# A change to a kernel

A Trainium2 kernel in Tile. Each change is traced through the code before it is run; then its result is given, and at the end why.

## The inputs

From the reference program:

~~~python
kernel_name = 'mk_prb_d1_jaxref_r8_73d949'
_drawn_inputs = setup_inputs
def setup_inputs(seed: int=0):
    np.random.seed(seed)
    _w = jnp.asarray
    def _L0_attn_setup():
        import jax, jax.numpy as jnp
        import numpy as np
        from math import sqrt
        ROPE_BASE = 6000.0
        def _rope_tables(seq_len, rope_dim, dtype):
            inv_freq = 1.0 / ROPE_BASE ** (jnp.arange(0, rope_dim, 2, dtype=jnp.float32) / rope_dim)
            t = jnp.arange(seq_len, dtype=jnp.float32)
            freqs = jnp.outer(t, inv_freq)
            emb = jnp.concatenate([freqs, freqs], axis=-1)
            return (jnp.cos(emb).astype(dtype), jnp.sin(emb).astype(dtype))
        def _rotate_half(x):
            x1, x2 = jnp.split(x, 2, axis=-1)
            return jnp.concatenate([-x2, x1], axis=-1)
        key = jax.random.key(seed)
        k1, k2, k3 = jax.random.split(key, 3)
        B, S, D = (2, 256, 128)
        H, DK = (16, 64)
        x = jax.random.normal(k1, (B, S, D), dtype=jnp.float32)
        W_qkv = jax.random.normal(k2, (3, H, DK, D), dtype=jnp.float32) * 0.02
        W_o = jax.random.normal(k3, (D, H * DK), dtype=jnp.float32) * 0.02
        return {'x': x, 'W_qkv': W_qkv, 'W_o': W_o}
    _L0_attn_in = _L0_attn_setup()
    def _L0_ffn_setup():
        import jax, jax.numpy as jnp
        import numpy as np
        TOP_K = 2
        key = jax.random.key(seed)
        ks = jax.random.split(key, 5)
        B, T, D, F, E = (2, 256, 128, 512, 8)
        x = jax.random.normal(ks[0], (B, T, D), dtype=jnp.float32)
        router_w = jax.random.normal(ks[1], (D, E + 1), dtype=jnp.float32) * 0.02
        router_b = jax.random.normal(ks[2], (E + 1,), dtype=jnp.float32) * 0.02
        w1 = jax.random.normal(ks[3], (E, D, F), dtype=jnp.float32) * 0.02
        w2 = jax.random.normal(ks[4], (E, F, D), dtype=jnp.float32) * 0.02
        return {'x': x, 'router_w': router_w, 'router_b': router_b, 'w1': w1, 'w2': w2}
    _L0_ffn_in = _L0_ffn_setup()
    _d = {'L0_attn_x': _L0_attn_in['x'], 'L0_attn_W_qkv': _L0_attn_in['W_qkv'], 'L0_attn_W_o': _L0_attn_in['W_o'], 'L0_ffn_router_w': _L0_ffn_in['router_w'], 'L0_ffn_router_b': _L0_ffn_in['router_b'], 'L0_ffn_w1': _L0_ffn_in['w1'], 'L0_ffn_w2': _L0_ffn_in['w2']}
    _x0 = _d['L0_attn_x']
    _d['L0_attn_x'] = jax.random.normal(jax.random.fold_in(jax.random.key(seed), 1), (32, 256, 128), dtype=_x0.dtype)
    del _x0
    return _d
def setup_inputs(seed=0):
    import zlib
    import numpy as np
    out = dict(_drawn_inputs(seed))
    spreads = {}
    factors = {'L0_ffn_router_b': 4.64,
     'L0_ffn_w1': 5.693,
     'L0_ffn_w2': 5.602,
     'L0_attn_W_qkv': 2.808,
     'L0_attn_W_o': 2.831}
    for name, (base, spread) in spreads.items():
        noise = np.random.default_rng([zlib.crc32(name.encode()), seed]).standard_normal(out[name].shape)
        drawn = base * np.exp(spread * noise) if base else spread * noise
        out[name] = jnp.asarray(drawn.astype(out[name].dtype))
    for name, factor in factors.items():
        out[name] = (out[name] * factor).astype(out[name].dtype)
    return out
~~~

## The kernel

This version passes the check below. Lines that stand in the diff are not repeated here, as marked.

~~~python
import math
from contextlib import ExitStack
import numpy as np
import concourse.bass as bass
import concourse.tile as tile
from concourse import mybir
from concourse.masks import make_identity
from concourse._compat import with_exitstack
F32 = mybir.dt.float32
F32R = mybir.dt.float32r
BF16 = mybir.dt.bfloat16
I32 = mybir.dt.int32
U32 = mybir.dt.uint32
AF = mybir.ActivationFunctionType
ALU = mybir.AluOpType
AX = mybir.AxisListType
PSUM = bass.MemoryType.PSUM
DRAM = bass.MemoryType.DRAM
P = 128
SEQ = 256
D = 128
H = 16
DK = 64
FF = 512
E = 8
E1 = 9
GT = 512
BLK = 512
BIG = 1.0e30
ROPE_BASE = 6000.0
def n_blocks(ntok):
    return 2 * ntok // BLK + E
@with_exitstack
def tile_attention_moe(
    ctx: ExitStack,
    tc: tile.TileContext,
    x: bass.AP,
    wqk: bass.AP,
    wv: bass.AP,
    wo: bass.AP,
    rw: bass.AP,
    rb: bass.AP,
    w1: bass.AP,
    w2: bass.AP,
    rope: bass.AP,
    mask: bass.AP,
    tri: bass.AP,
    iota: bass.AP,
    out: bass.AP,
):
    nc = tc.nc
    NB_, S_, D_ = x.shape
    NTOK = NB_ * S_
    NT = NTOK // P
    NG = NTOK // GT
    NBLK = n_blocks(NTOK)
    NSLOT = NBLK * BLK
    NJ = NTOK // BLK
    xf = x.rearrange("b s d -> (b s) d")
    of = out.rearrange("b s d -> (b s) d")
    def grp(ap, g):
        return ap[g * GT : (g + 1) * GT, :].rearrange("(n p) d -> p n d", p=P)
    dram = ctx.enter_context(tc.tile_pool(name="dram", bufs=1, space=DRAM))
    dr3 = ctx.enter_context(tc.tile_pool(name="dr3", bufs=3, space=DRAM))
    cp = ctx.enter_context(tc.tile_pool(name="cp", bufs=1))
    p1 = ctx.enter_context(tc.tile_pool(name="p1", bufs=1))
    p2 = ctx.enter_context(tc.tile_pool(name="p2", bufs=2))
    p3 = ctx.enter_context(tc.tile_pool(name="p3", bufs=3))
    p4 = ctx.enter_context(tc.tile_pool(name="p4", bufs=4))
    p6 = ctx.enter_context(tc.tile_pool(name="p6", bufs=6))
    psA = ctx.enter_context(tc.tile_pool(name="psA", bufs=2, space=PSUM))
    psS = ctx.enter_context(tc.tile_pool(name="psS", bufs=2, space=PSUM))
    psT = ctx.enter_context(tc.tile_pool(name="psT", bufs=2, space=PSUM))
    psO = ctx.enter_context(tc.tile_pool(name="psO", bufs=1, space=PSUM))
    psY = ctx.enter_context(tc.tile_pool(name="psY", bufs=1, space=PSUM))
    xnd = dram.tile([NTOK, D], F32, name="xnd")
    xnt = dram.tile([NG, P, 2, GT], F32, name="xnt")
    accd = dram.tile([NTOK, D], F32, name="accd")
# ... lines 79 to 92 stand in the diff
        nc.scalar.copy(hi, src)
        nc.vector.tensor_tensor(out=lo, in0=src, in1=hi.bitcast(F32), op=ALU.subtract)
    def mm3(ps, ah, al, bh, bl, first=True, last=True):
        nc.tensor.matmul(ps, ah, bh, start=first, stop=False)
        nc.tensor.matmul(ps, ah, bl, start=False, stop=False)
        nc.tensor.matmul(ps, al, bh, start=False, stop=last)
    NQK = 2 * 2 * 4 * P
    wqk_h = cp.tile([P, NQK], F32R, name="wqk_h")
    wqk_l = cp.tile([P, NQK], F32R, name="wqk_l")
    wv_h = cp.tile([P, H * DK], F32R, name="wv_h")
    wv_l = cp.tile([P, H * DK], F32R, name="wv_l")
    wo_h = cp.tile([P, 8, P], F32R, name="wo_h")
# ... lines 105 to 119 stand in the diff
        nc.vector.memset(rwt, 0.0)
# ... lines 121 to 127 stand in the diff
    iota_sb = cp.tile([P, NIO], F32, name="iota_sb")
    def route_constants():
        trit = p2.tile([P, P], F32, tag="trit", name="trit", bufs=1)
        nc.sync.dma_start(trit, tri)
        nc.vector.tensor_copy(tri_sb, trit)
        nc.vector.memset(ones_sb, 1.0)
        nc.sync.dma_start(iota_sb, iota)
    io_e = iota_sb[:, 0:E1]
    io_blk = iota_sb[:, 16 : 16 + NBLK]
# ... lines 137 to 159 stand in the diff
    def after(n, f):
        later.setdefault(now[0] + n, []).append(f)
    def run_later():
        for f in later.pop(now[0], []):
            f()
    def flush_later():
# ... lines 166 to 179 stand in the diff
        return xn
    def turn_x(g, xn):
        ps = psA.tile([P, GT], F32, tag="psA", name="ps_xt")
        for i in range(4):
            nc.tensor.transpose(ps[:, i * P : (i + 1) * P], xn[:, i, :], ident)
        hl = p2.tile([P, 2, GT], F32R, tag="xhl", name="xhl")
        split(hl[:, 0, :], hl[:, 1, :], ps)
        nc.sync.dma_start(xnt[g], hl.bitcast(F32))
        return hl
    def logits(g, hl):
        pl = psA.tile([P, 4, 128], F32, tag="psA", name="ps_lg")
        for i in range(4):
            mm3(pl[:, i, 0:16], hl[:, 0, i * P : (i + 1) * P], hl[:, 1, i * P : (i + 1) * P], rw_h, rw_l)
        nc.vector.tensor_tensor(
# ... lines 194 to 211 stand in the diff
            xs = []
            for k in range(2):
                wh, wl = wcols(q, k)
                ps = psA.tile([P, 2, SEQ], F32, tag="psA", name="ps_x")
                mm3(ps, wh, wl, hl[:, 0, :], hl[:, 1, :])
                a = p2.tile([P, 2, SEQ], F32, tag=f"ma{k}", name="ma", bufs=1)
                b = p2.tile([P, 2, SEQ], F32, tag=f"mb{k}", name="mb", bufs=1)
                nc.vector.tensor_tensor(out=a, in0=ps, in1=cosb, op=ALU.mult)
                nc.vector.tensor_tensor(out=b, in0=ps, in1=sinb, op=ALU.mult)
                xs.append((a, b))
            (x1c, x1s), (x2c, x2s) = xs
            v = lambda t: t[:, q, :].rearrange("p (a b) -> p a b", a=2)
            nc.gpsimd.tensor_tensor(out=v(st["r1"]), in0=x1c, in1=x2s, op=ALU.subtract)
            nc.gpsimd.tensor_tensor(out=v(st["r2"]), in0=x2c, in1=x1s, op=ALU.add)
        def keep(q):
            hl = st["hl"]
            for k in range(2):
                wh, wl = wcols(q, 2 + k)
                ps = psA.tile([P, GT], F32, tag="psA", name="ps_n")
                mm3(ps, wh, wl, hl[:, 0, :], hl[:, 1, :])
                nc.scalar.copy(st["n"][:, k, q, :], ps)
        def bounce():
            dq = st["dq"]
            f = lambda t: t.rearrange("p a b -> p (a b)")
            dv = dq.rearrange("h r a b -> h r (a b)")
            nc.sync.dma_start(dv[:, 0:16, :], f(st["r1"]))
            nc.sync.dma_start(dv[:, 16:32, :], f(st["r2"]))
            for k in range(2):
                nc.sync.dma_start(dv[4 * k : 4 * k + 4, 32:64, :], f(st["n"][:, k]))
            qk = [p6.tile([P, 2, GT], F32, tag="qk", name="qk") for _ in range(4)]
            src = dq.rearrange("(j w) r a b -> (w r) j a b", w=2)
            for j in range(4):
                nc.sync.dma_start(qk[j], src[:, j])
            st["qk"] = qk
            st["v"] = p2.tile([P, 4, 8 * DK], F32, tag="v", name="v")
        def val(i):
            hl = st["hl"]
            ps = psA.tile([P, 8 * DK], F32, tag="psA", name="ps_v")
            c = slice(hq * 8 * DK, (hq + 1) * 8 * DK)
            t = slice(i * P, (i + 1) * P)
            mm3(ps, hl[:, 0, t], hl[:, 1, t], wv_h[:, c], wv_l[:, c])
            nc.scalar.copy(st["v"][:, i, :], ps)
        steps = [
            lambda: (load(), rot(0)), lambda: rot(1), lambda: keep(0), lambda: (keep(1), bounce()),
            lambda: val(0), lambda: val(1), lambda: val(2), lambda: val(3),
        ]
        return st, steps
    ysum = {}
    class Step:
        pass
    def scores(p):
        qk, t0 = p.st["qk"][p.j], p.b * SEQ
        s = [psS.tile([P, 384], F32, tag="psS", name="ps_s") for _ in range(2)]
        for c in range(2):
            for w in range(2):
                r = slice(w * DK, (w + 1) * DK)
                o = s[w][:, 0:P] if c == 0 else s[w][:, P:384]
                nc.tensor.matmul(
                    o, qk[r, 0, t0 + c * P : t0 + (c + 1) * P], qk[r, 1, t0 : t0 + (c + 1) * P],
                    start=True, stop=True,
                )
        nm = p4.tile([P, 4], F32, tag="nm", name="nm")
        p.sm = p4.tile([P, 4], F32, tag="sm", name="sm")
        p.pr = []
        for w in range(2):
            e = p6.tile([P, 384], F32, tag="pr", name="pr")
            p.pr.append(e)
            for c in range(2):
                q = slice(0, P) if c == 0 else slice(P, 384)
                k = slice(2 * w + c, 2 * w + c + 1)
                nc.vector.tensor_tensor_reduce(
                    out=s[w][:, q], in0=s[w][:, q], in1=mask_sb[:, q], scale=-0.125, scalar=3.0e38,
                    op0=ALU.add, op1=ALU.min, accum_out=nm[:, k],
                )
                nc.scalar.activation(e[:, q], s[w][:, q], AF.Exp, bias=nm[:, k], scale=-1.0, accum_out=p.sm[:, k])
    def flip(p):
        rs = p4.tile([P, 4], F32, tag="rs", name="rs")
        nc.vector.reciprocal(rs, p.sm)
        p.et = []
        for w in range(2):
            e = p.pr[w]
            for c in range(2):
                q = slice(0, P) if c == 0 else slice(P, 384)
                nc.vector.tensor_scalar(
                    out=e[:, q], in0=e[:, q], scalar1=rs[:, 2 * w + c : 2 * w + c + 1], scalar2=None, op0=ALU.mult
                )
            pt = psT.tile([P, 384], F32, tag="psT", name="ps_t")
            for c in range(3):
                nc.tensor.transpose(pt[:, c * P : (c + 1) * P], e[:, c * P : (c + 1) * P], ident)
            et = p4.tile([P, 384], F32, tag="et", name="et")
            nc.scalar.copy(et, pt)
            p.et.append(et)
    def mix_in(p):
        st, j, b, t0 = p.st, p.j, p.b, p.b * SEQ
        if b == 0:
            st["o"] = psO.tile([P, GT], F32, tag="psO", name="ps_o")
        po, v = st["o"], st["v"]
        for w in range(2):
            et = p.et[w]
            oo = po[w * DK : (w + 1) * DK, t0 : t0 + SEQ]
            hc = (2 * j + w) * DK
            nc.tensor.matmul(oo, v[:, 2 * b, hc : hc + DK], et[:, 0:SEQ], start=True, stop=False)
            nc.tensor.matmul(oo[:, P:], v[:, 2 * b + 1, hc : hc + DK], et[:, SEQ:], start=False, stop=True)
        if b == 1:
            oh = p2.tile([P, GT], F32R, tag="oh", name="oh")
            ol = p2.tile([P, GT], F32R, tag="ol", name="ol")
            split(oh, ol, po)
            after(1, lambda: project(p.g, p.hq * 4 + j, oh, ol))
    def project(g, c, oh, ol):
        if c == 0:
            ysum[g] = psY.tile([P, GT], F32, tag="psY", name="ps_y")
        mm3(ysum[g], wo_h[:, c, :], wo_l[:, c, :], oh, ol, first=c == 0, last=c == 7)
        if c == 7:
            ys = p2.tile([P, GT], F32, tag="ys", name="ys")
            nc.scalar.copy(ys, ysum.pop(g))
            after(1, lambda: finish(g, ys))
    def finish(g, ys):
        ps = psA.tile([P, 4, P], F32, tag="psA", name="ps_at")
        for i in range(4):
            nc.tensor.transpose(ps[:, i, :], ys[:, i * P : (i + 1) * P], ident)
        xt = p3.tile([P, 4, D], F32, tag="xt", name="xt")
        nc.sync.dma_start(xt, grp(xf, g))
        nc.vector.tensor_tensor(out=xt, in0=xt, in1=ps, op=ALU.add)
        nc.sync.dma_start(grp(accd, g), xt)
    gate = cp.tile([P, NT, 2], F32, name="gate")
    gid = cp.tile([P, NT], F32, name="gid")
# ... lines 338 to 351 stand in the diff
            nc.sync.dma_start(t[:, 0, :], w1[e])
            nc.sync.dma_start(t[:, 1, :], w2[e])
            hl = p2.tile([P, 2, 2, FF], F32R, tag="wt", name="ehl")
# ... lines 355 to 449 stand in the diff
            if i == 0:
                box["xn"] = p2.tile([P, 4, D], F32, tag="xn", name="xn")
                nc.sync.dma_start(box["xn"], grp(xnd, g))
            t = g * 4 + i
            for c in range(2):
                ins = nc.gpsimd.indirect_dma_start(
                    out=xg[:, :], out_offset=bass.IndirectOffsetOnAxis(ap=slot[:, c, t : t + 1], axis=0),
                    in_=box["xn"][:, i, :], in_offset=None,
                )
                tc.declare_no_dep(ins.ins, group="scatter", reason="every row of xg is written once")
                tc.add_to_no_dep_group("scatter", ins.ins)
                tc.keep_in_program_order(ins)
        return [lambda i=i: one(i) for i in range(4)]
    def moe():
        wts, xbs, hls, hhs, pys = {}, {}, {}, {}, {}
        def fetch(j):
            wt = p2.tile([P, 2, 2, FF], F32R, tag=("wt", "wt", "v")[j % 3], name="wt")
            wts[j] = wt
            nc.gpsimd.indirect_dma_start(
                out=wt.bitcast(F32).rearrange("p a b c -> p (a b c)"), out_offset=None, in_=wsc[:, :],
                in_offset=bass.IndirectOffsetOnAxis(ap=bidx[:, j : j + 1], axis=0),
            )
        def fetch_x(j):
            xb = p2.tile([P, 4, D], F32, tag="xb", name="xb")
            nc.sync.dma_start(xb, xg[j * BLK : (j + 1) * BLK, :].rearrange("(n p) d -> p n d", p=P))
            xbs[j] = xb
        def turn(j):
            xb = xbs.pop(j)
            ps = psT.tile([P, BLK], F32, tag="psT", name="ps_xb")
            for i in range(4):
                nc.tensor.transpose(ps[:, i * P : (i + 1) * P], xb[:, i, :], ident)
            hl = p2.tile([P, 2, BLK], F32R, tag="xhl", name="xbl")
            split(hl[:, 0], hl[:, 1], ps)
            hls[j] = hl
        def front(j, f):
            wt, hl = wts[j], hls[j]
            fc = slice(f * P, (f + 1) * P)
            pool, tag = ((psA, "psA"), (psS, "psS"))[f % 2]
            ph = pool.tile([P, BLK], F32, tag=tag, name="ps_h")
            mm3(ph, wt[:, 0, 0, fc], wt[:, 1, 0, fc], hl[:, 0, :], hl[:, 1, :])
            hg = p2.tile([P, BLK], F32, tag="hg", name="hg")
            nc.scalar.activation(hg, ph, AF.Gelu)
            hh = p6.tile([P, 2, BLK], F32R, tag="qk", name="hh")
            nc.vector.tensor_copy(hh[:, 0], hg)
            nc.vector.tensor_tensor(out=hh[:, 1], in0=hg, in1=hh[:, 0].bitcast(F32), op=ALU.subtract)
            hhs[j, f] = hh
        def back(j, f):
            wt, hh = wts[j], hhs.pop((j, f))
            fc = slice(f * P, (f + 1) * P)
            if f == 0:
                pool, tag = ((psY, "psY"), (psO, "psO"))[j % 2]
                pys[j] = pool.tile([P, BLK], F32, tag=tag, name="ps_my")
            mm3(pys[j], wt[:, 0, 1, fc], wt[:, 1, 1, fc], hh[:, 0], hh[:, 1], first=f == 0, last=f == 3)
            if f == 3:
                ys = p2.tile([P, BLK], F32, tag="ys", name="mys")
                nc.scalar.copy(ys, pys.pop(j))
                pys[j] = ys
        def store(j):
            ys = pys.pop(j)
            pt = psT.tile([P, 4, P], F32, tag="psT", name="ps_yt")
            for i in range(4):
                nc.tensor.transpose(pt[:, i, :], ys[:, i * P : (i + 1) * P], ident)
            yt = p2.tile([P, 4, D], F32, tag="oh", name="yt")
            nc.scalar.copy(yt, pt)
            nc.sync.dma_start(yg[j * BLK : (j + 1) * BLK, :].rearrange("(n p) d -> p n d", p=P), yt)
        LAG = 3
        for j in range(min(3, NBLK)):
            fetch(j)
        fetch_x(0)
        fetch_x(1)
        turn(0)
        for i in range(4 * NBLK + LAG + 3):
            j, f = divmod(i, 4)
            if j < NBLK:
                if f == 1 and j + 2 < NBLK:
                    fetch_x(j + 2)
                if f == 1 and j + 1 < NBLK:
                    turn(j + 1)
                front(j, f)
            k = i - LAG
            if 0 <= k < 4 * NBLK:
                back(*divmod(k, 4))
                if k % 4 == 3 and k // 4 + 3 < NBLK:
                    fetch(k // 4 + 3)
            k -= 2
            if k >= 0 and k % 4 == 3:
                store(k // 4)
    def combine_steps(g):
        box = {}
        def one(i):
            if i == 0:
                box["xn"] = p2.tile([P, 4, D], F32, tag="xn", name="xn")
                nc.sync.dma_start(box["xn"], grp(xnd, g))
                box["ac"] = p3.tile([P, 4, D], F32, tag="xt", name="xt")
                nc.sync.dma_start(box["ac"], grp(accd, g))
                box["y"] = [p2.tile([P, 4, D], F32, tag=("xb", "hg")[c], name="yy") for c in range(2)]
            yy = box["y"]
            t = g * 4 + i
            for c in range(2):
                ins = nc.gpsimd.indirect_dma_start(
                    out=yy[c][:, i, :], out_offset=None, in_=yg[:, :],
                    in_offset=bass.IndirectOffsetOnAxis(ap=gslot[:, c, t : t + 1], axis=0),
                )
        def add(i):
            xn, ac, yy = box["xn"], box["ac"], box["y"]
            t = g * 4 + i
            for src, gt in ((xn, gid[:, t : t + 1]), (yy[0], gate[:, t, 0:1]), (yy[1], gate[:, t, 1:2])):
                nc.vector.scalar_tensor_tensor(
                    out=ac[:, i, :], in0=src[:, i, :], scalar=gt, in1=ac[:, i, :], op0=ALU.mult, op1=ALU.add
                )
            if i == 3:
# ... lines 561 to 578 stand in the diff
            for b in range(2):
                p = Step()
# ... lines 581 to 587 stand in the diff
            hl = turn_x(g, xn)
            after(2, lambda: logits(g, hl))
        after(2, second)
    def tick(i):
        if i < NF:
            p = flow[i]
            p.st = sts[p.u]
            scores(p)
        if todo:
            todo.pop(0)()
        if 0 <= i - 2 < NF:
            mix_in(flow[i - 2])
        run_later()
# ... lines 601 to 611 stand in the diff
        late += fetches
        lgrp += [g] * 4
        addq += adds
    nlate, nadd = 0, 0
    LAGC = 6
    for i in range(NF + 2):
        u, k = divmod(i, 8)
        if i == MID:
            flush_later()
            while early:
                f = early.pop(0)
# ... lines 623 to 630 stand in the diff
                f = early.pop(0)
                if f:
                    f()
        else:
            if nlate < len(late) and i >= 16 * (lgrp[nlate] + 1) + 8:
                late[nlate]()
                nlate += 1
            if nlate - nadd > LAGC:
                addq[nadd]()
                nadd += 1
        now[0] = i
        tick(i)
    flush_later()
    while nadd < len(addq):
        if nlate < len(late):
            late[nlate]()
            nlate += 1
        addq[nadd]()
        nadd += 1
_INS = ["x", "wqk", "wv", "wo", "rw", "rb", "w1", "w2", "rope", "mask", "tri", "iota"]
def constants(ntok):
    inv = (1.0 / np.float32(ROPE_BASE) ** (np.arange(0, 32, 2, dtype=np.float32) / np.float32(32))).astype(np.float32)
    ang = np.outer(np.arange(SEQ, dtype=np.float32), inv).astype(np.float32)
    rope = np.stack([np.cos(ang), np.sin(ang)]).astype(np.float32)
    rope = np.ascontiguousarray(np.tile(rope.transpose(2, 0, 1), (8, 1, 1)))
    dm = np.triu(np.full((P, P), -BIG, np.float32), 1)
    mask = np.concatenate([dm, np.zeros((P, P), np.float32), dm], axis=1)
    tri = np.triu(np.ones((P, P), np.float32), 1)
    nblk, nj = n_blocks(ntok), ntok // BLK
    row = np.zeros(16 + nblk + nj + 65, np.float32)
    row[:E1] = np.arange(E1)
    row[16 : 16 + nblk] = np.arange(nblk)
    row[16 + nblk : 16 + nblk + nj] = np.arange(nj) * BLK
    row[16 + nblk + nj : -1] = np.tril(np.ones((E, E), np.float32), -1).ravel()
    iota = np.tile(row, (P, 1)).astype(np.float32)
    iota[:, -1] = np.arange(P)
    return {"rope": rope, "mask": mask, "tri": tri, "iota": iota}
def layout(L0_attn_x, L0_attn_W_qkv, L0_attn_W_o, L0_ffn_router_w, L0_ffn_router_b, L0_ffn_w1, L0_ffn_w2):
    w = np.asarray(L0_attn_W_qkv)
# ... lines 670 to 676 stand in the diff
    d = {
        "x": L0_attn_x, "wqk": wqk, "wv": wv, "wo": wo, "rw": L0_ffn_router_w, "rb": L0_ffn_router_b,
        "w1": L0_ffn_w1, "w2": w2,
    }
    d = {k: np.ascontiguousarray(v) for k, v in d.items()}
    d.update(constants(L0_attn_x.shape[0] * L0_attn_x.shape[1]))
    return d
def kernel(**inputs):
    import concourse.bacc as bacc
    from concourse.bass_utils import run_bass_kernel_spmd
    data = layout(**inputs)
    nc = bacc.Bacc("TRN2", target_bir_lowering=False, num_devices=1)
    arrays, args = {}, []
    for name in _INS:
        a = data[name]
        arrays[f"in_{name}"] = a
        args.append(nc.dram_tensor(f"in_{name}", a.shape, mybir.dt.from_np(a.dtype), kind="ExternalInput").ap())
    shape = data["x"].shape
    args.append(nc.dram_tensor("out_0", shape, F32, kind="ExternalOutput").ap())
    with tile.TileContext(nc) as tc:
        tile_attention_moe(tc, *args)
    r = run_bass_kernel_spmd(nc, [arrays], core_ids=[0])
    return r.results[0]["out_0"]
~~~

## The check

Each version is built for the chip and then run in the instruction-level simulator with its race detector on. The run must end, and the outputs must be finite and agree with the reference within bounds. A version can fail by a data race, a semaphore race, a deadlock, NaN or inf, wrong values, a read of memory that it has not written, or a refusal by the build. The simulator fills memory that was never written with NaN and refuses most reads of bytes that still belong to an earlier tile. Tile gives a tile its slot at its first write; tiles of one tag take their slots in the order in which the code first writes them, while other ready work may be reordered; a deadlock over slots is found when the kernel is built.

## Change 1, to the kernel above

~~~diff
--- before.py
+++ after.py
@@ -79,14 +79,14 @@
     xg = dram.tile([NSLOT + NTOK, D], F32, name="xg")
     yg = dram.tile([NSLOT + P, D], F32, name="yg")
     wsc = dram.tile([E * P, 4 * FF], F32, name="wsc")
+    eps = cp.tile([P, 1], F32, name="eps")
+    nc.vector.memset(eps, 1e-5)
+    warm = cp.tile([P, 1], F32, name="warm")
+    nc.scalar.activation(warm, eps, AF.Sqrt)
     ident = cp.tile([P, P], F32, name="ident")
     make_identity(nc, ident)
     rope_sb = cp.tile([P, 2, SEQ], F32, name="rope_sb")
-    nc.sync.dma_start(rope_sb, rope)
     mask_sb = cp.tile([P, 384], F32, name="mask_sb")
-    nc.sync.dma_start(mask_sb, mask)
-    eps = cp.tile([P, 1], F32, name="eps")
-    nc.vector.memset(eps, 1e-5)
     cosb = rope_sb[:, 0:1, :].to_broadcast([P, 2, SEQ])
     sinb = rope_sb[:, 1:2, :].to_broadcast([P, 2, SEQ])
     def split(hi, lo, src):
@@ -105,15 +105,16 @@
     wo_l = cp.tile([P, 8, P], F32R, name="wo_l")
     rw_h = cp.tile([P, 16], F32R, name="rw_h")
     rw_l = cp.tile([P, 16], F32R, name="rw_l")
-    def load_split(hi, lo, src, n):
+    def load_split(hi, lo, src):
+        n = src.shape[1]
+        t = p2.tile([P, 1024], F32, tag="wt", name="wtmp")
+        nc.sync.dma_start(t[:, :n], src)
         for c in range(0, n, 512):
-            m = min(512, n - c)
-            t = p2.tile([P, 512], F32, tag="hg", name="wtmp")
-            nc.sync.dma_start(t[:, :m], src[:, c : c + m])
-            split(hi[:, c : c + m], lo[:, c : c + m], t[:, :m])
-    def weights_first():
-        load_split(wqk_h, wqk_l, wqk, NQK)
-        load_split(wv_h, wv_l, wv, H * DK)
+            d = slice(c, min(n, c + 512))
+            split(hi[:, d], lo[:, d], t[:, d])
+    def wqk_half(hq):
+        c = slice(hq * 1024, (hq + 1) * 1024)
+        load_split(wqk_h[:, c], wqk_l[:, c], wqk[:, c])
     rwt = cp.tile([P, 16], F32, name="rwt")
     rbb = cp.tile([P, E1], F32, name="rbb")
     def weights_rest():
@@ -121,7 +122,7 @@
         nc.sync.dma_start(rwt[:, :E1], rw)
         split(rw_h, rw_l, rwt)
         nc.sync.dma_start(rbb, rb.partition_broadcast(P))
-        load_split(wo_h.rearrange("p a b -> p (a b)"), wo_l.rearrange("p a b -> p (a b)"), wo, H * DK)
+        load_split(wo_h.rearrange("p a b -> p (a b)"), wo_l.rearrange("p a b -> p (a b)"), wo)
     tri_sb = cp.tile([P, P], BF16, name="tri_sb")
     ones_sb = cp.tile([P, P], BF16, name="ones_sb")
     NIO = iota.shape[1]
@@ -137,23 +138,20 @@
     io_thr = iota_sb[:, 16 + NBLK : 16 + NBLK + NJ]
     io_p = iota_sb[:, NIO - 1 : NIO]
     io_tri = iota_sb[:, NIO - 65 : NIO - 1]
-    mean = cp.tile([P, NT], F32, name="mean")
     rstd = cp.tile([P, NT], F32, name="rstd")
-    def stats(g0, g1):
-        n = (g1 - g0) * 4
-        mv = p1.tile([P, NT, 2], F32, tag="mv", name="mv")
-        for g in range(g0, g1):
-            xt = p3.tile([P, 4, D], F32, tag="xt", name="xt")
-            nc.sync.dma_start(xt, grp(xf, g))
-            for i in range(4):
-                bs = p4.tile([P, 6], F32, tag="bs", name="bs")
-                nc.vector.bn_stats(out=bs, in_=xt[:, i, :])
-                nc.vector.bn_aggr(out=mv[:, g * 4 + i, :], in_=bs)
+    mv = cp.tile([P, NT, 2], F32, name="mv")
+    def moments(g):
+        xt = p3.tile([P, 4, D], F32, tag="xt", name="xt")
+        nc.sync.dma_start(xt, grp(xf, g))
+        for i in range(4):
+            bs = p4.tile([P, 6], F32, tag="bs", name="bs")
+            nc.vector.bn_stats(out=bs, in_=xt[:, i, :])
+            nc.vector.bn_aggr(out=mv[:, g * 4 + i, :], in_=bs)
+        return xt
+    def spread(g0, g1):
         sl = slice(g0 * 4, g1 * 4)
-        nc.vector.tensor_copy(mean[:, sl], mv[:, sl, 0])
-        sd = p1.tile([P, NT], F32, tag="sd", name="sd")
-        nc.scalar.activation(sd[:, sl], mv[:, sl, 1], AF.Sqrt, bias=eps)
-        nc.vector.reciprocal(rstd[:, sl], sd[:, sl])
+        nc.scalar.activation(rstd[:, sl], mv[:, sl, 1], AF.Sqrt, bias=eps)
+        nc.vector.reciprocal(rstd[:, sl], rstd[:, sl])
     lg = cp.tile([P, NT, E1], F32, name="lg")
     later = {}
     now = [0]
@@ -166,14 +164,15 @@
         while later:
             now[0] += 1
             run_later()
-    def norm(g):
-        xt = p3.tile([P, 4, D], F32, tag="xt", name="xt")
-        nc.sync.dma_start(xt, grp(xf, g))
+    def norm(g, xt=None):
+        if xt is None:
+            xt = p3.tile([P, 4, D], F32, tag="xt", name="xt")
+            nc.sync.dma_start(xt, grp(xf, g))
         xn = p2.tile([P, 4, D], F32, tag="xn", name="xn")
         for i in range(4):
             t = g * 4 + i
             nc.vector.tensor_scalar(
-                out=xn[:, i, :], in0=xt[:, i, :], scalar1=mean[:, t : t + 1], scalar2=rstd[:, t : t + 1],
+                out=xn[:, i, :], in0=xt[:, i, :], scalar1=mv[:, t, 0:1], scalar2=rstd[:, t : t + 1],
                 op0=ALU.subtract, op1=ALU.mult,
             )
         nc.sync.dma_start(grp(xnd, g), xn)
@@ -194,18 +193,20 @@
             out=lg[:, g * 4 : g * 4 + 4, :], in0=pl[:, :, 0:E1],
             in1=rbb.unsqueeze(1).to_broadcast([P, 4, E1]), op=ALU.add,
         )
-    def proj_steps(g, hq):
+    def proj_steps(g, hq, ready=None):
         st = {}
         def load():
-            hl = p2.tile([P, 2, GT], F32R, tag="xhl2", name="xhl2")
-            nc.sync.dma_start(hl.bitcast(F32), xnt[g])
+            hl = ready
+            if hl is None:
+                hl = p2.tile([P, 2, GT], F32R, tag="xhl2", name="xhl2")
+                nc.sync.dma_start(hl.bitcast(F32), xnt[g])
             st["hl"] = hl
             st["dq"] = dr3.tile([8, DK, 2, GT], F32, tag="dq", name="dq")
             st["r1"] = p2.tile([P, 2, GT], F32, tag="r1", name="r1")
             st["r2"] = p2.tile([P, 2, GT], F32, tag="r2", name="r2")
             st["n"] = p1.tile([P, 2, 2, GT], F32, tag="nn", name="nn")
         def wcols(q, k):
-            c = ((q * 2 + hq) * 4 + k) * P
+            c = ((hq * 2 + q) * 4 + k) * P
             return wqk_h[:, c : c + P], wqk_l[:, c : c + P]
         def rot(q):
             hl = st["hl"]
@@ -338,14 +339,19 @@
     slot = cp.tile([P, 2, NT], I32, name="slot")
     gslot = cp.tile([P, 2, NT], I32, name="gslot")
     bidx = cp.tile([P, NBLK], I32, name="bidx")
-    def zero_fill():
-        z = p1.tile([P, D], F32, tag="zz", name="zz")
-        nc.vector.memset(z, 0.0)
-        n = NSLOT // P
-        for i in range(0, n, 8):
-            ins = nc.gpsimd.dma_start(xg[i * P : (i + 8) * P, :].rearrange("(n p) d -> p n d", p=P), z.unsqueeze(1).to_broadcast([P, 8, D]))
+    zero = cp.tile([P, D], F32, name="zero")
+    def zero_step(i):
+        def f():
+            if i == 0:
+                nc.vector.memset(zero, 0.0)
+                ins = nc.sync.dma_start(yg[NSLOT:, :], zero)
+                tc.keep_in_program_order(ins)
+            ins = nc.sync.dma_start(
+                xg[i * 8 * P : (i + 1) * 8 * P, :].rearrange("(n p) d -> p n d", p=P),
+                zero.unsqueeze(1).to_broadcast([P, 8, D]),
+            )
             tc.keep_in_program_order(ins)
-        nc.gpsimd.dma_start(yg[NSLOT:, :], z)
+        return f
     def expert_step(e):
         def f():
             t = p2.tile([P, 2, FF], F32, tag="wt", name="ewt")
@@ -355,95 +361,127 @@
             split(hl[:, 0], hl[:, 1], t)
             nc.sync.dma_start(wsc[e * P : (e + 1) * P, :], hl.bitcast(F32).rearrange("p a b c -> p (a b c)"))
         return f
-    def route():
+    rt = {}
+    def route_softmax(g0, g1):
+        n = (g1 - g0) * 4
+        sl = slice(g0 * 4, g1 * 4)
+        B3 = [P, n, E1]
+        lv = lg[:, sl, :]
+        r = p2.tile([P, NT], F32, tag="r_a", name="r_a")
+        nc.vector.tensor_reduce(out=r[:, :n], in_=lv, axis=AX.X, op=ALU.max)
+        nc.vector.tensor_tensor(out=lv, in0=lv, in1=r[:, :n].unsqueeze(2).to_broadcast(B3), op=ALU.subtract)
+        nc.scalar.activation(lv, lv, AF.Exp)
+        def second():
+            q = p2.tile([P, NT], F32, tag="r_a", name="r_b")
+            nc.vector.tensor_reduce(out=q[:, :n], in_=lv, axis=AX.X, op=ALU.add)
+            nc.vector.reciprocal(q[:, :n], q[:, :n])
+            nc.vector.tensor_tensor(out=lv, in0=lv, in1=q[:, :n].unsqueeze(2).to_broadcast(B3), op=ALU.mult)
+        after(1, second)
+    tix = cp.tile([P, 2, NT], F32, name="tix")
+    def route_top(g):
+        tv = p2.tile([P, 4, 8], F32, tag="r_tv", name="r_tv")
+        ti = p2.tile([P, 4, 8], U32, tag="r_ti", name="r_ti")
+        for i in range(4):
+            pv = lg[:, g * 4 + i, :]
+            nc.vector.max(out=tv[:, i, :], in_=pv)
+            nc.vector.max_index(out=ti[:, i, :], in_max=tv[:, i, :], in_values=pv)
+        sl = slice(g * 4, g * 4 + 4)
+        nc.vector.tensor_copy(gate[:, sl, :], tv[:, :, 0:2])
+        nc.vector.tensor_copy(tix[:, :, sl], ti[:, :, 0:2].rearrange("p a b -> p b a"))
+    def route_steps():
         B3 = [P, NT, E1]
         n3 = NT * E1
-        big = [p2.tile([P, 4 * FF], F32, tag="wt", name="r_big") for _ in range(2)]
-        view = lambda k, i: big[k][:, i * n3 : (i + 1) * n3].rearrange("p (a b) -> p a b", b=E1)
-        mx = p1.tile([P, NT], F32, tag="r_a", name="r_a")
-        nc.vector.tensor_reduce(out=mx, in_=lg, axis=AX.X, op=ALU.max)
-        pb = view(0, 0)
-        nc.vector.tensor_tensor(out=pb, in0=lg, in1=mx.unsqueeze(2).to_broadcast(B3), op=ALU.subtract)
-        nc.scalar.activation(pb, pb, AF.Exp)
-        sm = p1.tile([P, NT], F32, tag="r_a", name="r_s")
-        nc.vector.tensor_reduce(out=sm, in_=pb, axis=AX.X, op=ALU.add)
-        nc.vector.reciprocal(sm, sm)
-        nc.vector.tensor_tensor(out=pb, in0=pb, in1=sm.unsqueeze(2).to_broadcast(B3), op=ALU.mult)
-        tv = p2.tile([P, NT, 8], F32, tag="xb", name="r_tv")
-        ti = p2.tile([P, NT, 8], U32, tag="hg", name="r_ti")
-        for t in range(NT):
-            nc.vector.max(out=tv[:, t, :], in_=pb[:, t, :])
-            nc.vector.max_index(out=ti[:, t, :], in_max=tv[:, t, :], in_values=pb[:, t, :])
-        nc.vector.tensor_copy(gate, tv[:, :, 0:2])
-        ix = p1.tile([P, 2, NT], F32, tag="r_ix", name="r_ix")
-        for c in range(2):
-            nc.vector.tensor_copy(ix[:, c, :], ti[:, :, c])
-        oh = [view(0, 1), view(0, 2)]
-        for c in range(2):
+        ns = {}
+        def view(k, i):
+            return ns["big"][k][:, i * n3 : (i + 1) * n3].rearrange("p (a b) -> p a b", b=E1)
+        def s0():
+            ns["big"] = [p2.tile([P, 4 * FF], F32, tag="wt", name="r_big") for _ in range(2)]
+            ns["oh"] = oh = [view(0, 1), view(0, 2)]
+            for c in range(2):
+                nc.vector.tensor_tensor(
+                    out=oh[c], in0=tix[:, c, :].unsqueeze(2).to_broadcast(B3),
+                    in1=io_e.unsqueeze(1).to_broadcast(B3), op=ALU.is_equal,
+                )
+        def s1():
+            oh = ns["oh"]
+            t0 = p2.tile([P, NT], F32, tag="r_a", name="r_t0")
+            nc.vector.tensor_tensor(out=gid, in0=oh[0][:, :, E], in1=gate[:, :, 0], op=ALU.mult)
+            nc.vector.tensor_tensor(out=t0, in0=oh[1][:, :, E], in1=gate[:, :, 1], op=ALU.mult)
+            nc.vector.tensor_tensor(out=gid, in0=gid, in1=t0, op=ALU.add)
+            ns["m"] = p1.tile(B3, BF16, tag="r_m", name="r_m")
+            nc.vector.tensor_tensor(out=ns["m"], in0=oh[0], in1=oh[1], op=ALU.add)
+        HT = min(32, NT)
+        def count(dst, lhs):
+            def f():
+                for a in range(0, NT, HT):
+                    ps = psA.tile([P, HT, E1], F32, tag="psA", name="ps_r")
+                    nc.tensor.matmul(ps, lhs, ns["m"][:, a : a + HT, :], start=True, stop=True)
+                    nc.vector.tensor_copy(view(*dst)[:, a : a + HT, :], ps)
+            return f
+        def scan(k, i):
+            def f():
+                cur = ns.get("cur", view(0, 0))
+                nxt = view(1, 1 + i)
+                nc.vector.tensor_copy(nxt[:, 0:k, :], cur[:, 0:k, :])
+                nc.vector.tensor_tensor(out=nxt[:, k:, :], in0=cur[:, k:, :], in1=cur[:, : NT - k, :], op=ALU.add)
+                ns["cur"] = nxt
+            return f
+        def s2():
+            pre, cur, tot = view(1, 0), ns["cur"], view(0, 0)
+            nc.vector.tensor_tensor(out=pre, in0=pre, in1=cur, op=ALU.add)
+            nc.vector.tensor_tensor(out=pre, in0=pre, in1=tot, op=ALU.subtract)
+        def s3():
+            cnt = ns["cur"][:, NT - 1, 0:E]
+            cmp_ = p1.tile([P, E, NJ], F32, tag="r_cmp", name="r_cmp")
             nc.vector.tensor_tensor(
-                out=oh[c], in0=ix[:, c, :].unsqueeze(2).to_broadcast(B3),
-                in1=io_e.unsqueeze(1).to_broadcast(B3), op=ALU.is_equal,
+                out=cmp_, in0=cnt.unsqueeze(2).to_broadcast([P, E, NJ]),
+                in1=io_thr.unsqueeze(1).to_broadcast([P, E, NJ]), op=ALU.is_gt,
             )
-        t0 = p1.tile([P, NT], F32, tag="r_a", name="r_t0")
-        nc.vector.tensor_tensor(out=gid, in0=oh[0][:, :, E], in1=gate[:, :, 0], op=ALU.mult)
-        nc.vector.tensor_tensor(out=t0, in0=oh[1][:, :, E], in1=gate[:, :, 1], op=ALU.mult)
-        nc.vector.tensor_tensor(out=gid, in0=gid, in1=t0, op=ALU.add)
-        m = p1.tile(B3, BF16, tag="r_m", name="r_m")
-        nc.vector.tensor_tensor(out=m, in0=oh[0], in1=oh[1], op=ALU.add)
-        pre = view(1, 0)
-        tot = pb
-        HT = min(32, NT)
-        for dst, lhs in ((pre, tri_sb), (tot, ones_sb)):
-            for a in range(0, NT, HT):
-                ps = psA.tile([P, HT, E1], F32, tag="psA", name="ps_r")
-                nc.tensor.matmul(ps, lhs, m[:, a : a + HT, :], start=True, stop=True)
-                nc.vector.tensor_copy(dst[:, a : a + HT, :], ps)
-        cum = [view(1, 1), view(1, 2)]
-        cur, k, i = tot, 1, 0
+            nb = p1.tile([P, E], F32, tag="r_nb", name="r_nb")
+            nc.vector.tensor_reduce(out=nb, in_=cmp_, axis=AX.X, op=ALU.add)
+            c2 = p1.tile([P, E, E], F32, tag="r_c2", name="r_c2")
+            nc.vector.tensor_tensor(
+                out=c2, in0=nb.unsqueeze(1).to_broadcast([P, E, E]),
+                in1=io_tri.rearrange("p (a b) -> p a b", a=E), op=ALU.mult,
+            )
+            beg = p1.tile([P, E], F32, tag="r_beg", name="r_beg")
+            end = p1.tile([P, E], F32, tag="r_end", name="r_end")
+            nc.vector.tensor_reduce(out=beg, in_=c2, axis=AX.X, op=ALU.add)
+            nc.vector.tensor_tensor(out=end, in0=beg, in1=nb, op=ALU.add)
+            base = p1.tile([P, E1], F32, tag="r_base", name="r_base")
+            nc.vector.memset(base, float(NSLOT))
+            nc.vector.tensor_scalar(out=base[:, 0:E], in0=beg, scalar1=float(BLK), scalar2=None, op0=ALU.mult)
+            ns["base"], ns["end"] = base, end
+        def s4():
+            pre = view(1, 0)
+            nc.vector.tensor_tensor(out=pre, in0=pre, in1=ns["base"].unsqueeze(1).to_broadcast(B3), op=ALU.add)
+        def s5(c):
+            def f():
+                oh = ns["oh"][c]
+                t0 = p2.tile([P, NT], F32, tag="r_a", name="r_t0")
+                nc.vector.tensor_tensor(out=oh, in0=oh, in1=view(1, 0), op=ALU.mult)
+                nc.vector.tensor_reduce(out=t0, in_=oh, axis=AX.X, op=ALU.add)
+                nc.vector.tensor_copy(slot[:, c, :], t0)
+                nc.vector.tensor_scalar(out=t0, in0=t0, scalar1=float(NSLOT), scalar2=None, op0=ALU.min)
+                nc.vector.tensor_copy(gslot[:, c, :], t0)
+            return f
+        def s6():
+            be = ns["big"][0][:, 3 * n3 : 3 * n3 + NBLK * E].rearrange("p (a b) -> p a b", b=E)
+            nc.vector.tensor_tensor(
+                out=be, in0=io_blk.unsqueeze(2).to_broadcast([P, NBLK, E]),
+                in1=ns["end"].unsqueeze(1).to_broadcast([P, NBLK, E]), op=ALU.is_ge,
+            )
+            ej = p1.tile([P, NBLK], F32, tag="r_ej", name="r_ej")
+            nc.vector.tensor_reduce(out=ej, in_=be, axis=AX.X, op=ALU.add)
+            nc.vector.tensor_scalar(out=ej, in0=ej, scalar1=float(E - 1), scalar2=float(P), op0=ALU.min, op1=ALU.mult)
+            nc.vector.tensor_scalar(out=ej, in0=ej, scalar1=io_p, scalar2=None, op0=ALU.add)
+            nc.vector.tensor_copy(bidx, ej)
+        out_ = [s0, s1, count((1, 0), tri_sb), count((0, 0), ones_sb)]
+        k, i = 1, 0
         while k < NT:
-            nxt = cum[i]
-            nc.vector.tensor_copy(nxt[:, 0:k, :], cur[:, 0:k, :])
-            nc.vector.tensor_tensor(out=nxt[:, k:, :], in0=cur[:, k:, :], in1=cur[:, : NT - k, :], op=ALU.add)
-            cur, k, i = nxt, 2 * k, 1 - i
-        nc.vector.tensor_tensor(out=pre, in0=pre, in1=cur, op=ALU.add)
-        nc.vector.tensor_tensor(out=pre, in0=pre, in1=tot, op=ALU.subtract)
-        cnt = cur[:, NT - 1, 0:E]
-        cmp_ = p1.tile([P, E, NJ], F32, tag="r_cmp", name="r_cmp")
-        nc.vector.tensor_tensor(
-            out=cmp_, in0=cnt.unsqueeze(2).to_broadcast([P, E, NJ]),
-            in1=io_thr.unsqueeze(1).to_broadcast([P, E, NJ]), op=ALU.is_gt,
-        )
-        nb = p1.tile([P, E], F32, tag="r_nb", name="r_nb")
-        nc.vector.tensor_reduce(out=nb, in_=cmp_, axis=AX.X, op=ALU.add)
-        c2 = p1.tile([P, E, E], F32, tag="r_c2", name="r_c2")
-        nc.vector.tensor_tensor(
-            out=c2, in0=nb.unsqueeze(1).to_broadcast([P, E, E]),
-            in1=io_tri.rearrange("p (a b) -> p a b", a=E), op=ALU.mult,
-        )
-        beg = p1.tile([P, E], F32, tag="r_beg", name="r_beg")
-        end = p1.tile([P, E], F32, tag="r_end", name="r_end")
-        nc.vector.tensor_reduce(out=beg, in_=c2, axis=AX.X, op=ALU.add)
-        nc.vector.tensor_tensor(out=end, in0=beg, in1=nb, op=ALU.add)
-        base = p1.tile([P, E1], F32, tag="r_base", name="r_base")
-        nc.vector.memset(base, float(NSLOT))
-        nc.vector.tensor_scalar(out=base[:, 0:E], in0=beg, scalar1=float(BLK), scalar2=None, op0=ALU.mult)
-        nc.vector.tensor_tensor(out=pre, in0=pre, in1=base.unsqueeze(1).to_broadcast(B3), op=ALU.add)
-        for c in range(2):
-            nc.vector.tensor_tensor(out=oh[c], in0=oh[c], in1=pre, op=ALU.mult)
-            nc.vector.tensor_reduce(out=t0, in_=oh[c], axis=AX.X, op=ALU.add)
-            nc.vector.tensor_copy(slot[:, c, :], t0)
-            nc.vector.tensor_scalar(out=t0, in0=t0, scalar1=float(NSLOT), scalar2=None, op0=ALU.min)
-            nc.vector.tensor_copy(gslot[:, c, :], t0)
-        be = big[0][:, 3 * n3 : 3 * n3 + NBLK * E].rearrange("p (a b) -> p a b", b=E)
-        nc.vector.tensor_tensor(
-            out=be, in0=io_blk.unsqueeze(2).to_broadcast([P, NBLK, E]),
-            in1=end.unsqueeze(1).to_broadcast([P, NBLK, E]), op=ALU.is_ge,
-        )
-        ej = p1.tile([P, NBLK], F32, tag="r_ej", name="r_ej")
-        nc.vector.tensor_reduce(out=ej, in_=be, axis=AX.X, op=ALU.add)
-        nc.vector.tensor_scalar(out=ej, in0=ej, scalar1=float(E - 1), scalar2=float(P), op0=ALU.min, op1=ALU.mult)
-        nc.vector.tensor_scalar(out=ej, in0=ej, scalar1=io_p, scalar2=None, op0=ALU.add)
-        nc.vector.tensor_copy(bidx, ej)
+            out_.append(scan(k, i))
+            k, i = 2 * k, 1 - i
+        return out_ + [s2, s3, s4, s5(0), s5(1), s6]
     def scatter_steps(g):
         box = {}
         def one(i):
@@ -561,18 +599,24 @@
                 nc.sync.dma_start(grp(of, g), ac)
         return [lambda i=i: one(i) for i in range(4)], [lambda i=i: add(i) for i in range(4)]
     ctx.enter_context(tc.manual_schedule(engines={mybir.EngineType.PE}))
-    stats(0, 1)
-    weights_first()
-    hl0 = turn_x(0, norm(0))
+    x0 = moments(0)
+    spread(0, 1)
+    wqk_half(0)
+    nc.sync.dma_start(rope_sb, rope)
+    hl0 = turn_x(0, norm(0, x0))
     units = [(g, hq) for g in range(NG) for hq in range(2)]
     sts, todo = {}, []
-    sts[0], steps = proj_steps(*units[0])
-    for f in steps:
+    sts[0], steps = proj_steps(*units[0], ready=hl0)
+    for f in steps[:4]:
         f()
+    nc.sync.dma_start(mask_sb, mask)
+    load_split(wv_h, wv_l, wv)
+    for f in steps[4:]:
+        f()
+    wqk_half(1)
+    sts[1], todo = proj_steps(*units[1], ready=hl0)
     weights_rest()
     logits(0, hl0)
-    if NG > 1:
-        stats(1, NG)
     flow = []
     for u, (g, hq) in enumerate(units):
         for j in range(4):
@@ -581,7 +625,7 @@
                 p.u, p.g, p.hq, p.j, p.b = u, g, hq, j, b
                 flow.append(p)
     NF = len(flow)
-    MID = NF // 2 + 2
+    MID = 5 * NF // 8 + 2
     def norm_flow(g):
         xn = norm(g)
         def second():
@@ -601,11 +645,18 @@
         if 0 <= i - 1 < NF:
             flip(flow[i - 1])
     early = []
-    for g in range(1, NG):
-        early += [lambda g=g: norm_flow(g), None, None]
-    early += [route_constants, zero_fill, None] + [expert_step(e) for e in range(E)] + [route, None, None, None, None]
+    bounds = [1, 3, 6, 10, NG]
+    for a, b in zip(bounds, bounds[1:]):
+        early += [lambda g=g: moments(g) for g in range(a, b)]
+        early.append(lambda a=a, b=b: spread(a, b))
+        for g in range(a, b):
+            early += [lambda g=g: norm_flow(g), None]
+    early += [None, None, lambda: route_softmax(0, NG // 2), None, lambda: route_softmax(NG // 2, NG), None]
+    tops = [lambda g=g: route_top(g) for g in range(NG)]
+    early += tops + route_steps() + [None]
     for g in range(NG):
         early += scatter_steps(g)
+    side = [route_constants] + [zero_step(i) for i in range(NSLOT // P // 8)] + [expert_step(e) for e in range(E)]
     late, lgrp, addq = [], [], []
     for g in range(NG):
         fetches, adds = combine_steps(g)
@@ -623,8 +674,10 @@
                 if f:
                     f()
             moe()
-        if k == 0 and u + 1 < len(units):
+        if k == 0 and 0 < u < len(units) - 1:
             sts[u + 1], todo = proj_steps(*units[u + 1])
+        if i < MID and side and i >= 20 and i % 2 == 0:
+            side.pop(0)()
         if i < MID:
             n = -(-len(early) // (MID - i))
             for _ in range(n):
@@ -670,7 +723,7 @@
     qk = w[:2].reshape(2, 2, 8, DK, D)
     parts = [qk[:, :, :, 0:16], qk[:, :, :, 16:32], qk[:, :, 0:4, 32:64], qk[:, :, 4:8, 32:64]]
     qk = np.stack([p.reshape(2, 2, P, D) for p in parts], axis=2)
-    wqk = qk.reshape(2 * 2 * 4 * P, D).T
+    wqk = qk.transpose(1, 0, 2, 3, 4).reshape(2 * 2 * 4 * P, D).T
     wv = w[2].reshape(H * DK, D).T
     wo = np.asarray(L0_attn_W_o).T.reshape(8, P, D).transpose(1, 0, 2).reshape(P, 8 * D)
     w2 = np.asarray(L0_ffn_w2).reshape(E, 4, P, D).transpose(0, 2, 1, 3).reshape(E, P, 4 * D)
~~~

### Trace

1. The hunks in diff order.
 - `eps` moves to the top. `warm` takes a Sqrt activation. The DMAs for `rope_sb` and `mask_sb` leave this spot.
 - `load_split` stages up to 1024 columns in p2 tag "wt", formerly "hg". `wqk_half(hq)` loads one half.
 - `mv` becomes persistent, `mean` and `sd` go, and `stats` splits into `moments` and `spread`. `norm` may take an `xt`.
 - `proj_steps` gains `ready`, and `wcols` has a new column order.
 - `zero_fill` becomes 20 sync DMAs from `zero`, one per `zero_step`.
 - `route` becomes `route_softmax`, `route_top` and `route_steps`, with "wt" tiles held across steps.
 - The prologue is reordered, and `MID` becomes 5*NF//8+2.
 - `early` is rebuilt, and a new list `side` holds constants, zero steps and expert steps.
 - The unit condition changes, and the host `wqk` is transposed.

2. Constants: NTOK = 8192, NT = 64, NG = 16, NBLK = 32+8 = 40, NSLOT = 20480, NJ = 16. There are 32 units and NF = 256, so MID = 162.

3. Prologue writers. `rope_sb` is loaded before the first `rot`. `mask_sb` and wv are loaded before `scores` and `val`. `wqk_half(1)` is traced before unit 1's steps, which run from tick 0. `cosb` is only a view, so making it before the DMA reads nothing. `warm` is written from `eps`, which the memset fills first. All of these close on program order with tracked dependencies.

4. Weight columns. The host array was [q, hq, part, P, D], and `transpose(1, 0, 2, 3, 4)` gives [hq, q, part, ...]. The kernel reads `((hq * 2 + q) * 4 + k) * P`. For hq=1, q=0, k=0 that is column 1024, exactly the start of `wqk_half(1)`. The two agree.

5. Statistics. `spread` writes `rstd` by Sqrt and then inverts it in place, an elementwise dependent pair that Tile orders. `scalar1=mv[:, t, 0:1]` and `scalar2=rstd[:, t : t + 1]` are both fp32 [P,1]; the Trainium skill's rule that two pointer scalars share a dtype (DVE: scalar operands) is met.

6. Is `hl0` overwritten while unit 1 still reads it? Unit 1's `val(3)` runs at tick 7. `norm_flow(1)` is popped at i=3 with now=2, so `turn_x(1)` runs at tick 4. `norm_flow(2)` is popped at i=5, so `turn_x(2)` runs at tick 6 and wants a slot for the third "xhl" tile. Its split can take the slot of `turn_x(1)`'s tile, whose readers are the `xnt[1]` DMA and `logits(1)`, traced before it at tick 6, so it need not wait for `val(3)`, which is later on PE. Does PE need that split first? psA runs val(2)→A, logits(1)→B, turn_x(2)→A, val(3)→B. B is freed by the `lg` add, which is independent of that split. `logits(2)` comes at tick 8, after `val(3)`. No cycle arises here.

7. Pop rate of `early`. Its length is moments 15 + spreads 4 + norm entries 30 = 49, then 6, then tops 16 (71), then route steps, one None, and scatters 64. The route steps are 4 + scans for k = 1,2,4,8,16,32 (6) + 6 = 16. The total is 152. At i=0, n = ceil(152/162) = 1. Later (152-i)/(162-i) stays below 1, so one entry pops per trip, with index equal to i. `norm_flow(15)` pops at 47 while its unit loads at i=232. Group 1 writes `xnt[1]` at tick 4 and loads at tick 8. Both have their writer first.

8. Positions of the routing. `s0` pops at i=71, `s1` at 72, `count((1, 0), tri_sb)` at 73, and `s6` at 86. Scatters run from 88 to 151.

9. Positions of `side`. It holds 1 + 20 + 8 = 29 entries, popped at `i >= 20 and i % 2 == 0`, so entry m pops at i = 20+2m. `route_constants` is at 20, the zero steps at 22 to 60, and expert e at 62+2e. All zero rows are traced before the first scatter at 88, and `iota_sb` before `s0`. The last experts are e4 at 70, e5 at 72, e6 at 74 and e7 at 76.

10. Experts 5, 6 and 7 therefore fall inside the routing span 71 to 86. Do they share memory with it? `s0` has `[p2.tile([P, 4 * FF], F32, tag="wt", name="r_big") for _ in range(2)]`. `expert_step` takes `t = p2.tile([P, 2, FF], F32, tag="wt", name="ewt")` and `hl = p2.tile([P, 2, 2, FF], F32R, tag="wt", name="ehl")`. The tag has 2 slots for all of them.

11. First writes in code order around that point:
 - i=70: t4 (DMA), hl4 (split).
 - i=71: `s0` writes `view(0, 1)`, so big[0] takes a slot.
 - i=72: side runs before early, so t5 (DMA), then hl5 (split).
 - i=73: `count` writes `view(1, 0)`, the first write of big[1].

12. Hand allocation. After e4 drains, big[0] takes one slot and t5 the other. hl5 is next. Can t5 be released for it? Its last readers are the `split(hl[:, 0], hl[:, 1], t)` instructions, which write hl5, so t5 waits on hl5. Can big[0] be released? `s6` still writes `be` in `ns["big"][0]`, and `s5` reads the one-hots there together with `view(1, 0)`. That view lives in big[1], whose first write stands behind hl5 in the tag's order. So big[0] waits on big[1], and big[1] on hl5.

13. Could reordering escape it? Tiles of one tag are first written in code order, so big[1] may not pass t5 and hl5, nor may t5 pass big[0]. Even a swap letting big[1] go first is excluded. In the old code all eight experts stood before `route`, so the two pairs never interleaved. The cycle here is independent of timing.

14. Space and refusals. Added are `zero` 512 B, `tix` 512 B, `mv` 512 B and small tiles, against removed `mean`, `zz`, `sd`, `r_ix` and the old `mv`; growth is small. `be` ends at 3*576+320 = 1728+320 = 2048, exactly the big tile's width. The psA count tile is 32*9*4 = 1152 B, within a bank. The `zero` DMAs on sync carry fp32 to fp32, with no cast.

15. Weighing. The weight layout, zero rows and `hl0` reuse close by steps 4, 9 and 6. The fault in steps 11 to 13 is certain on every schedule: hl5 needs a "wt" slot while big[0] and t5 hold both, and neither can be freed first. The build's slot allocation should meet it before anything runs. The forecast is a deadlock.

Verdict before the run: it deadlocks (chance of passing: 3 in 100).

### Result

The version deadlocked.

~~~text
DeadlockException: Deadlock detected!
Tile xn_6783 (needed by I-6784, InstDMACopy from kernel.py::490) is waiting for a slot of tag 'xn' (without tag= or offset=, a tile's tag is its name) of pool 'p2' (bufs=2); all of that tag's slots are held by xn_6284, xn_6561.
Tile ehl_5296 (needed by I-5297, InstTensorCopy from kernel.py::93) is waiting for a slot of tag 'wt' of pool 'p2' (bufs=2); all of that tag's slots are held by ewt_5293, r_big_5240.
Tile xt_9069 (needed by I-9070, InstDMACopy from kernel.py::334) is waiting for a slot of tag 'xt' (without tag= or offset=, a tile's tag is its name) of pool 'p3' (bufs=3); all of that tag's slots are held by xt_6047, xt_7049, xt_8059.
Tile xhl2_6310 (needed by I-6311, InstDMACopy from kernel.py::202) is waiting for a slot of tag 'xhl2' (without tag= or offset=, a tile's tag is its name) of pool 'p2' (bufs=2); all of that tag's slots are held by xhl2_5324, xhl2_5809.
Tile ps_x_5398 (needed by I-5399, InstMatmult from kernel.py::96) is waiting for a slot of tag 'psA' of pool 'psA' (bufs=2); all of that tag's slots are held by ps_r_5374, ps_r_5377.
If the tiles on a line above must be live at the same time, raise bufs= for their tag or give some of them another tag.
  line 749, in kernel: with tile.TileContext(nc) as tc:
~~~

## Trying a fix

Steps 11 to 13 found this fault. `ehl_5296` is hl5, `ewt_5293` is t5 and `r_big_5240` is big[0]; `ps_r_5374` and `ps_r_5377` are the counts awaiting big[1]. The repair must place every expert before `s0` at i=71, so `side` starts earlier.

~~~diff
--- before.py
+++ after.py
@@ -677,5 +677,5 @@
         if k == 0 and 0 < u < len(units) - 1:
             sts[u + 1], todo = proj_steps(*units[u + 1])
-        if i < MID and side and i >= 20 and i % 2 == 0:
+        if i < MID and side and i >= 12 and i % 2 == 0:
             side.pop(0)()
         if i < MID:
~~~

Entry m of `side` now pops at 12+2m, so the last expert, m=28, pops at 68, before `s0` at 71. Both "wt" slots then drain without needing routing, and big[0] and big[1] hold them until `s6`. `route_constants` at 12 depends on nothing later, and no tile is added. The other waits in the message look like consequences of the stalled counts. The remaining risk is an ordering fault in the later, never-run part. Chance of passing: 83 in 100.

The patched version passed the check.

The pass confirms that starting `side` at 12 removes the deadlock; the patched version was not run on a chip. It cures the fault: no expert's pair stands any longer between the first writes of big[0] and big[1], which now wait for the last expert's tiles to leave their slots. Every entry of `side` is traced eight trips earlier, and experts 5 to 7 no longer stand among the routing steps. The try's "must place every expert before `s0`" is too strict: experts placed wholly after `s6` would not split the routing pair either. The forecast's "big[0] and big[1] hold them until `s6`" is wrong for big[1]: its last use is `s5(1)`, since `s6` touches only big[0]. The pass does not test each regrouped hunk alone.

## Why change 1 failed

The deciding rule comes from the check's description: tiles of one tag are first written in code order, so other ready work may move but big[1] may not pass the expert's pair.

Before the change, `early` held all eight `expert_step` entries before `route`, in one list, so each expert's pair had finished its first writes before the routing tiles began theirs.

On a chip. The build stops while the instructions are being ordered, so no program exists and nothing reaches a chip.

The trace in hindsight. Steps 10 to 13 decided it. The counts of 152 entries, `s0` at 71, `s6` at 86 and scatters from 88 recount correctly.

One detail is false. Step 1: "20 sync DMAs from `zero`, one per `zero_step`". `zero_step(0)` also writes `yg[NSLOT:, :]`, so there are 21, two of them in the first step.

The failing result shows that the build found no order that escapes the cycle; that none exists rests on the code-order rule of step 13.

To carry over. When work is moved into lists interleaved by loop index, list the first writes of each shared tag by index; where tiles already written cannot be released until a later tile of the tag is written, they and the tiles that the work traced in between needs live at once must fit together in the tag's slots.
